# A change to a kernel

A Trainium2 kernel in Tile. Each change is traced through the code before it is run; then its result is given, and at the end why.

## The inputs

From the reference program:

~~~python
kernel_name = 'mk_gnn_preln_d1_gnn_r8_42dbf4'
_drawn_inputs = setup_inputs
def setup_inputs(seed: int=0):
    np.random.seed(seed)
    _w = jnp.asarray
    def _rec_inputs():
        import jax
        import jax.numpy as jnp
        _gk = jax.random.key(seed)
        x = -0.0003713 + 1 * jax.random.normal(jax.random.fold_in(_gk, 1), (12500, 128), jnp.float32)
        src = jax.random.randint(jax.random.fold_in(_gk, 2), (200000,), 0, 12500, jnp.int32)
        dst = jax.random.randint(jax.random.fold_in(_gk, 3), (200000,), 0, 12500, jnp.int32)
        _o = jnp.argsort(dst, stable=True)
        src = src[_o]
        dst = dst[_o]
        edge_weight = jax.random.uniform(jax.random.fold_in(_gk, 12), (200000,), jnp.float32, 0.0, 0.999999)
        return (x, src, dst, edge_weight)
    x, src, dst, edge_weight = _rec_inputs()
    def _L0_gnn_setup():
        import jax
        import jax.numpy as jnp
        import numpy as np
        N = 12500
        D = 128
        M = 200000
        TOPK = 16
        DECAY_LAMBDA = 1.0
        key = jax.random.key(seed)
        ks = jax.random.split(key, 7)
        scale = 1.0 / np.sqrt(D)
        return {'node_feats': jax.random.normal(ks[0], (N, D), jnp.float32), 'edge_index': jax.random.randint(ks[1], (2, M), 0, N, dtype=jnp.int64), 'edge_dt': jax.random.uniform(ks[2], (M,), jnp.float32), 'W_self': jax.random.normal(ks[3], (D, D), jnp.float32) * scale, 'W_msg': jax.random.normal(ks[4], (D, D), jnp.float32) * scale, 'W_Q': jax.random.normal(ks[5], (D, D), jnp.float32) * scale, 'W_K': jax.random.normal(ks[6], (D, D), jnp.float32) * scale}
    _L0_gnn_all = _L0_gnn_setup()
    _L0_gnn_in = {k: v for k, v in _L0_gnn_all.items() if k in ('W_self', 'W_msg', 'W_Q', 'W_K')}
    del _L0_gnn_all
    return {'x': x, 'src': src, 'dst': dst, 'edge_weight': edge_weight, 'L0_gnn_W_self': _L0_gnn_in['W_self'], 'L0_gnn_W_msg': _L0_gnn_in['W_msg'], 'L0_gnn_W_Q': _L0_gnn_in['W_Q'], 'L0_gnn_W_K': _L0_gnn_in['W_K']}
def setup_inputs(seed=0):
    import zlib
    import numpy as np
    out = dict(_drawn_inputs(seed))
    spreads = {}
    factors = {}
    for name, (base, spread) in spreads.items():
        noise = np.random.default_rng([zlib.crc32(name.encode()), seed]).standard_normal(out[name].shape)
        drawn = base * np.exp(spread * noise) if base else spread * noise
        out[name] = jnp.asarray(drawn.astype(out[name].dtype))
    for name, factor in factors.items():
        out[name] = (out[name] * factor).astype(out[name].dtype)
    return out
~~~

## The kernel

This version passes the check below. Parts that the changes do not touch are left out, as marked.

~~~python
import math
from contextlib import ExitStack
import concourse.bass as bass
import concourse.tile as tile
from concourse import mybir
from concourse.bass import ds
from concourse.masks import make_identity
from concourse._compat import with_exitstack
F32 = mybir.dt.float32
BF16 = mybir.dt.bfloat16
I32 = mybir.dt.int32
U32 = mybir.dt.uint32
U8 = mybir.dt.uint8
AF = mybir.ActivationFunctionType
# ... lines 15 to 20 stand in the diff
EPS = 1e-5
NEG = -(2.0 ** 120)
FLOOR = -(2.0 ** 119)
GC = 12
NQ = 4
QC = GC // NQ
QN = P // NQ
SQ = 32
HALO = 64
QE = QC * P
HW = QE + HALO
WB = -(-HW // P)
CPR = 14
GPR = 2
MID = QN // 2 - 1
# ... lines 36 to 44 stand in the diff
    return ap.unsqueeze(2).to_broadcast([ap.shape[0], ap.shape[1], n])
def upper(ap):
    return ap.bitcast(BF16).rearrange("p (n two) -> p n two", two=2)[:, :, 1]
@with_exitstack
def gnn_layer(
# ... lines 50 to 56 left out
    w_msg: bass.AP,
    w_q: bass.AP,
    w_k: bass.AP,
    out: bass.AP,
):
# ... lines 62 to 74 stand in the diff
    RR = -(-CH // CPR)
    RF = M // RW
    REM = M - RF * RW
    assert RR <= P and RF > 1 and (REM == 0 or REM >= P)
    CW = max(GC * (G + 1), RR * CPR)
    DW = GPR * GC * P
    DR = -(-G // GPR)
    DL = HALO + DW + P
    DF = M // DW
# ... lines 84 to 105 stand in the diff
    a_qk = const.tile([P, P], F32, name="a_qk")
    wselfT = const.tile([P, P], F32, name="wselfT")
# ... lines 108 to 115 stand in the diff
    own = [min(GC, CH - GC * g) for g in range(G)]
# ... lines 117 to 123 stand in the diff
                in_offset=bass.IndirectOffsetOnAxis(ap=index(j), axis=0))
        return d
    AT_ONCE = 32
# ... lines 127 to 129 left out
    def gathers_begun(n, behind=None):
        for _ in range(n):
            g, j = begun.pop(0)
            d = gather(g, j, j + 1, lambda j: idx_all[:, GC * g + j:GC * g + j + 1], x if g < RAW else h_tab)
            if behind is not None:
                tc.add_manual_dep(d.ins, behind.ins.name, SYNC, reason="behind a step of the beginning")
    def mm(*args, **how):
        pe["last"] = nc.tensor.matmul(*args, **how)
    def turn(*args):
        pe["last"] = nc.tensor.transpose(*args)
    def gather_behind(g, j):
        if j < own[g]:
            d = gather(g, j, j + 1, lambda j: idx_all[:, GC * g + j:GC * g + j + 1])
            tc.add_manual_dep(d.ins, pe["last"].ins.name, SYNC, reason="behind a product")
    def row_stats(pool, rows, n, name, between=lambda: None):
        st = pool.tile([rows.shape[0], n, 6], F32, bufs=1, name=f"st{name}")
        for t in range(n):
            if t == 3:
                between()
            nc.vector.bn_stats(st[:, t, :], rows[:, t, :])
        (m0, v0), (m1, v1) = ((st[:, :, k], st[:, :, k + 1]) for k in (1, 4))
        sm = pool.tile([rows.shape[0], n], F32, bufs=1, name=f"sm{name}")
        dm = pool.tile([rows.shape[0], n], F32, bufs=1, name=f"dm{name}")
        rs = pool.tile([rows.shape[0], n], F32, bufs=1, name=f"rs{name}")
        nc.vector.tensor_sub(dm, m0, m1)
        nc.vector.tensor_add(sm, m0, m1)
        nc.vector.scalar_tensor_tensor(dm, dm, D / 4.0, dm, op0=OP.mult, op1=OP.mult)
        nc.vector.tensor_add(rs, v0, v1)
        nc.vector.tensor_add(rs, rs, dm)
        nc.vector.tensor_scalar(rs, rs, 1.0 / D, EPS, op0=OP.mult, op1=OP.add)
        nc.scalar.sqrt(rs, rs)
        return rs, sm
    norms = []
    def normed(rows, n0, n1, rs, sm):
        if n0 == 0:
            nc.vector.reciprocal(rs, rs)
            nc.vector.scalar_tensor_tensor(sm, sm, -0.5, rs, op0=OP.mult, op1=OP.mult)
        for t in range(n0, n1):
            norms.append(nc.scalar.activation(rows[:, t, :], rows[:, t, :], AF.Relu, bias=sm[:, t:t + 1],
                                              scale=rs[:, t:t + 1]))
            n = len(norms)
            if 9 <= n <= HT and n % 3 == 0:
                gathers_begun(1, norms[-1])
    def raw_stats(g):
# ... lines 174 to 180 stand in the diff
    HP = largest_divisor(N, P)
    HT = N // HP
    sizes, left = [], HT
    for n in (5, 10, 20, 25, 25, 15):
        sizes.append(min(n, left))
        left -= sizes[-1]
    sizes = [n for n in sizes + [left] if n]
    cuts = [(a, b) for a, b in ((0, HP - HP % 16), (HP - HP % 16, HP)) if a < b]
    by_part = lambda a: a[0:N, :].rearrange("(p t) d -> p t d", t=HT)
    with tc.tile_pool(name="edges", bufs=1) as ep, ExitStack() as stage:
# ... lines 191 to 201 stand in the diff
            return [(p, q) for p, q in ((a, m), (m, b)) if p < q]
        def load_rows(t, a):
            for p0, p1 in sixteens(0, RF):
                nc.sync.dma_start(t[p0:p1, 0:RW], a[p0 * RW:p1 * RW].rearrange("(p c) -> p c", c=RW))
            if REM:
                nc.sync.dma_start(t[RF:RF + 1, 0:REM], a[RF * RW:M].rearrange("(p c) -> p c", p=1))
                nc.sync.dma_start(t[RF:RF + 1, REM:RW], a[0:RW - REM].rearrange("(p c) -> p c", p=1))
        def to_columns(rows, lo, put):
            for j0 in range(0, CPR, 4):
                j1 = min(j0 + 4, CPR)
                pt = bank("t", 2)
                for j in range(j0, j1):
                    nc.tensor.transpose(pt[:, (j - j0) * RR:(j - j0 + 1) * RR],
                                        rows[:, lo + j * P:lo + (j + 1) * P], ident[0:RR, 0:RR])
                put(lambda t: t[:, j0:j1, :],
                    pt[:, 0:(j1 - j0) * RR].rearrange("e (j p) -> e j p", p=RR))
        load_rows(src_r, src)
        nc.sync.dma_start(b_i[:, 1:UV], bass.AP(dst.tensor, dst.offset + QE - 1, [[QE, 1], [QE, UV - 1]]))
        make_identity(nc, ident)
        nc.gpsimd.iota(nvec, pattern=[[0, 1]], base=0, channel_multiplier=1,
# ... lines 222 to 227 stand in the diff
                nc.sync.dma_start(dst_r[p0:p1, :],
                                  bass.AP(dst.tensor, dst.offset + p0 * DW - HALO, [[DW, p1 - p0], [1, DL]]))
            nc.sync.dma_start(dst_r[DK:DK + 1, 0:HALO + M - DK * DW],
                              dst[DK * DW - HALO:M].rearrange("(p c) -> p c", p=1))
        xs, t = [], 0
        for i, n in enumerate(sizes):
            xg = prep.tile([HP, n, D], F32, name=f"xg{i}")
            for a, b in cuts:
# ... lines 236 to 258 stand in the diff
        nc.vector.tensor_copy(src_f[:, 4 * P:], src_r[:, 4 * P:RW])
# ... lines 260 to 272 stand in the diff
        dst_f = dst_r.bitcast(F32)
        near = m_r[:, :, 0, :]
        def lanes_made():
            for t in qh:
# ... lines 277 to 286 left out
            nc.vector.tensor_scalar(mid, nmod, -float(MID), None, op0=OP.add)
            of_part = form[:, 0:2 * NQ].rearrange("p (k c) -> p k c", c=2)
            nc.vector.tensor_scalar(of_part[:, :, 0], lane, mid, 2.0 * BIG, op0=OP.mult, op1=OP.mult)
            nc.vector.tensor_scalar(of_part[:, :, 1], lane, -BIG, None, op0=OP.mult)
# ... lines 291 to 303 stand in the diff
                c = HALO + QE * w
                nc.vector.tensor_scalar(near[:, w, :], dst_f[:, c:c + HW], dst_f[:, c - 1:c], float(MID + 1),
                                        op0=OP.subtract, op1=OP.subtract)
# ... lines 307 to 313 left out
        for i in range(len(xs)):
            if i + 1 < len(xs):
                stat[i + 1] = row_stats(prep, xs[i + 1][2], sizes[i + 1], f"x{i + 1}", lambda: between(i))
            else:
# ... lines 318 to 323 stand in the diff
        pw = bank("m", 2)
        nc.tensor.matmul(pw[:, 0:P], lhsT=ws[0], rhs=ws[1], start=True, stop=True)
        nc.tensor.transpose(pw[:, P:2 * P], ws[2], ident)
        nc.tensor.transpose(pw[:, 2 * P:3 * P], ws[3], ident)
        raw_normed(0)
        nc.scalar.mul(a_qk, pw[:, 0:P], 1.0 / math.sqrt(D))
        nc.scalar.copy(wselfT, pw[:, P:2 * P])
        nc.scalar.copy(wmsgT, pw[:, 2 * P:3 * P])
# ... lines 332 to 343 stand in the diff
                                       op0=OP.add, op1=OP.is_gt, accum_out=fell)
        spill = ep.tile([DR, NW], F32, name="spill")
        ends_at = lambda c: dst_f[:, c:c + DW - QE + 1:QE]
        c = HALO + QE
# ... lines 348 to 372 stand in the diff
        total = rows_pool.tile([1, 1], F32, name="total")
        nc.vector.tensor_reduce(total, pb[0:1, 0:4], axis=AX.X, op=OP.add)
        nc.vector.tensor_scalar(any_i, total, 1.0, None, op0=OP.min)
        nc.vector.tensor_scalar(uns, pb[0:1, 1:2], 1.0, None, op0=OP.min)
    later += [all_checked]
    def to_out(pool, po, hT_cols, agg, rden, x_t):
        agn = pool.tile([P, D], F32, name="agn")
        nc.scalar.activation(agn, agg, AF.Copy, scale=rden)
        nc.tensor.transpose(po[:, 0:P], agn, ident)
        aggT = pool.tile([P, P], F32, name="aggT")
# ... lines 383 to 388 left out
    def softmax_rest(pool, v16):
# ... lines 390 to 395 left out
        nc.scalar.activation(e16, v16, AF.Exp, bias=nm, accum_out=den)
        rden = pool.tile([P, 1], F32, name="rden")
        nc.vector.tensor_scalar(rden, den, 0.25, None, op0=OP.max)
# ... lines 399 to 440 stand in the diff
                    T[g]["hd"] = win.tile([P, GC, D], F32, name="hd", bufs=2)
# ... lines 442 to 452 stand in the diff
                a, b = SQ * (k // 4), SQ * (k % 4)
# ... lines 454 to 476 stand in the diff
            T[g]["v16"] = v16 = win.tile([P, TOPK], F32, name="v16")
            T[g]["nm"] = nm = win.tile([P, 1], F32, name="nm")
            nc.vector.max(v16[:, 0:8], ps)
            nc.vector.tensor_scalar(nm, v16[:, 0:1], CUT, -1.0, op0=OP.max, op1=OP.mult)
        def first_out(g):
            T[g]["rest"] = rest = win.tile([P, HW], F32, name="rest")
            nc.vector.match_replace(rest, T[g]["v16"][:, 0:8], T[g]["ps"][:, 0:HW], LOW)
        def second(g):
            nc.vector.max(T[g]["v16"][:, 8:16], T[g]["rest"])
        def second_out(g):
            nc.vector.match_replace(T[g]["rest"], T[g]["v16"][:, 8:16], T[g]["rest"], LOW)
        def exps(g):
            ps = T[g]["ps"][:, 0:HW]
            nc.scalar.activation(ps, ps, AF.Exp, bias=T[g]["nm"])
        def weights(g):
            T[g]["den"] = den = win.tile([P, 1], F32, name="den")
# ... lines 493 to 686 stand in the diff
    GP = largest_divisor(M // GR, P)
    GE = GR * GP
    NCHUNK = M // GE
    NB = NT + 1
    assert NCHUNK * GE == M and NB <= P
    with tc.tile_pool(name="gen", bufs=1) as gen, tc.If(nc.values_load(
            any_i[0:1, 0:1], min_val=0, max_val=1,
            skip_runtime_bounds_check_because="0 or 1") > 0):
        iot = gen.tile([P, TOPK + GE], F32, name="iot")
        nc.gpsimd.iota(iot, pattern=[[1, TOPK + GE]], base=0, channel_multiplier=0,
                       allow_small_or_imprecise_dtypes=True)
# ... lines 698 to 705 left out
        nc.gpsimd.iota(nid_g, pattern=[[P, NT]], base=0, channel_multiplier=1,
                       allow_small_or_imprecise_dtypes=True)
# ... lines 708 to 710 left out
        CP = largest_divisor(M, P)
# ... lines 712 to 716 left out
        count = gen.tile([CP, NB], F32, name="gcount")
# ... lines 718 to 720 left out
        pb = bank("m", 2)
        nc.tensor.matmul(pb[0:1, 0:NB], lhsT=ones[0:CP, :], rhs=count, start=True, stop=True)
        row = gen.tile([1, 4, NT + 1], F32, name="grow")
# ... lines 724 to 726 left out
        nc.vector.tensor_scalar(spread, uns, float(NCHUNK), 1.0, op0=OP.mult, op1=OP.add)
# ... lines 728 to 732 left out
        nc.vector.tensor_scalar(chi, chi, float(NCHUNK), None, op0=OP.min)
# ... lines 734 to 749 left out
        def chunk(k):
            k = nc.s_assert_within(k, 0, NCHUNK - 1,
                                   skip_runtime_bounds_check_because="the loop ends at NCHUNK or before")
# ... lines 753 to 762 left out
            hs = gen.tile([GP, GR, D], F32, name="ghs")
            nc.sync.dma_start(hs, h_edges[ds(k * GE, GE), :].rearrange("(c p) d -> p c d", p=GP))
            pt = bank("t", 2)
            for c in range(GR):
                nc.scalar.activation(hs[:, c, :], hs[:, c, :], AF.Copy, scale=dec[:, c:c + 1])
# ... lines 768 to 774 stand in the diff
            nc.vector.tensor_add(cand[:, TOPK:], ps[:, 0:GE], mask)
            nc.vector.tensor_copy(csrc[:, TOPK:], srcb)
# ... lines 777 to 791 left out
        def known(field, T, most, engines=None):
            more = {} if engines is None else {"engines": engines}
            return nc.values_load(rows_i[0:1, field, ds(T, 1)], min_val=0, max_val=most,
                                  skip_runtime_bounds_check_because="clamped above", **more)
        with tc.For_i(0, NT, 1) as T:
            n0 = known(0, T, N - P)
            nc.vector.tensor_copy(nid_t, nid_g[:, ds(T, 1)])
            h_r = gen.tile([P, D], F32, name="gh_r")
# ... lines 800 to 829 left out
def kernel(**inputs):
# ... lines 831 to 837 left out
    for name in _INS:
        a = _np.ascontiguousarray(inputs[name])
        arrays[f"in_{name}_dram"] = a
        args.append(nc.dram_tensor(f"in_{name}_dram", a.shape, _mybir.dt.from_np(a.dtype), kind="ExternalInput").ap())
    shape = arrays["in_x_dram"].shape
    args.append(nc.dram_tensor("out_0_dram", shape, F32, kind="ExternalOutput").ap())
# ... lines 844 to 847 left out
~~~

## The check

Each version is built for the chip and then run in the instruction-level simulator with its race detector on. The run must end, and the outputs must be finite and agree with the reference within bounds. A version can fail by a data race, a semaphore race, a deadlock, NaN or inf, wrong values, a read of memory that it has not written, or a refusal by the build. The simulator fills memory that was never written with NaN and refuses most reads of bytes that still belong to an earlier tile. Tile gives a tile its slot at its first write; tiles of one tag take their slots in the order in which the code first writes them, while other ready work may be reordered; a deadlock over slots is found when the kernel is built. The race detector takes semaphore waits and drains, with what follows from them, as order. Queue order serves between TensorE's matmuls and transposes, except in the row-tile case below; on another engine it does not order a compute instruction's write after an earlier compute instruction's read, whatever the distance. It also counts as data races, when nothing orders them, two engines on one PSUM bank and 32-partition quadrant, reads included; two matmuls from different row tiles of one tiling mode into one bank and quadrant; and two Pool instructions in which different Q7 cores both read or both write the same 16 partitions, the cores being counted from each operand's start partition. A wait on an engine's compute instruction covers its earlier compute instructions. Most reads of SBUF or PSUM bytes last written under another tensor's name are refused, padding included.

## Change 1, to the kernel above

~~~diff
--- before.py
+++ after.py
@@ -15,6 +15,7 @@
 OP = mybir.AluOpType
 AX = mybir.AxisListType
 SP = mybir.EngineType.SP
+ACT = mybir.EngineType.Activation
 PSUM = bass.MemoryType.PSUM
 P = 128
 TOPK = 16
@@ -36,9 +37,14 @@
 BIG = 2.0 ** 110
 CUT = -(2.0 ** 109)
 LOW = -(2.0 ** 126)
-TAIL = 3
-XT = 1024
 RAW = 5
+HB = 10
+SG = 2
+BN = 512
+BT = BN // P
+REACH = 64
+MQ = REACH + QN // 2
+MA = 2 * REACH + QN
 def largest_divisor(n, most):
     return max(d for d in range(1, most + 1) if n % d == 0)
 def bc(ap, n):
@@ -62,13 +68,15 @@
     nc = tc.nc
     N, D = x.shape
     (M,) = src.shape
-    assert D == P and N >= XT and M < 1 << 24
+    assert D == P and N >= BN and M < 1 << 24
     NT = -(-N // P)
     LAST = N - (NT - 1) * P
     CH = -(-M // P)
     G = -(-CH // GC)
-    assert G > TAIL + 2
-    U, TU = NQ * G, NQ * TAIL
+    U = NQ * G
+    NL = N * QE // M
+    assert NL * M == N * QE
+    NB = -(-N // BN)
     assert (CH - GC * (G - 1)) % QC == 0
     UV = -(-M // QE)
     RW = CPR * P
@@ -84,22 +92,22 @@
     DK = DF if M > DF * DW else DF - 1
     NW = GPR * NQ
     assert DR <= P and DK > 1 and DK * DW + P <= M and DK == DR - 1
+    RG = 4
+    assert DR * GPR % RG == 0
     const = ctx.enter_context(tc.tile_pool(name="const", bufs=1))
     dram = ctx.enter_context(tc.tile_pool(name="dram", bufs=1, space=bass.MemoryType.DRAM))
     psum = ctx.enter_context(tc.tile_pool(name="psum", bufs=1, space=PSUM))
-    h_tab = dram.tile([N + P, D], F32, name="h_tab")
-    x_end = dram.tile([XT + P, D], F32, name="x_end")
+    h_tab = dram.tile([N, D], F32, name="h_tab")
     m_rows = dram.tile([DR * GPR, NQ * 2 * HW], BF16, name="m_rows")
     h_edges = dram.tile([M, D], F32, name="h_edges")
     def bank(tag, bufs):
         return psum.tile([P, 512], F32, tag=tag, bufs=bufs, name=tag)
     ident = const.tile([P, P], F32, name="ident")
     ones = const.tile([P, 1], F32, name="ones")
-    quarters = const.tile([1, NQ, P], F32, name="quarters")
     nvec = const.tile([P, 1], F32, name="nvec")
     nmod = const.tile([P, 1], F32, name="nmod")
     apart = const.tile([2 * NQ + 1, P], BF16, name="apart")
-    rels = [const.tile([2 * NQ + 1, HW], BF16, name=f"rels{i}") for i in range(2)]
+    rels = [const.tile([2 * NQ + 1, RG * HW], BF16, name=f"rels{i}") for i in range(2)]
     qh = [const.tile([P, NQ * (P + QN)], F32, name=f"qh{i}") for i in range(3)]
     wt = [const.tile([P, WB * P], F32, name=f"wt{i}") for i in range(2)]
     wT = [const.tile([P, WB * P], F32, name=f"wT{i}") for i in range(2)]
@@ -108,8 +116,7 @@
     wmsgT = const.tile([P, P], F32, name="wmsgT")
     idx_all = const.tile([P, CW], I32, name="idx_all")
     dec_all = const.tile([P, CW], F32, name="dec_all")
-    idxo = const.tile([P, TAIL], I32, name="idxo")
-    row_i = const.tile([1, 2, U], I32, name="row_i")
+    row_i = const.tile([1, U], I32, name="row_i")
     any_i = const.tile([1, 1], I32, name="any_i")
     uns = const.tile([1, 1], F32, name="uns")
     rows_pool = ctx.enter_context(tc.tile_pool(name="rows", bufs=1))
@@ -117,7 +124,7 @@
     T = [{} for _ in range(G)]
     def gather(g, j0, j1, index, table=h_tab):
         if j0 == 0:
-            T[g]["hs"] = rows_pool.tile([P, GC, D], F32, name="hs", bufs=8)
+            T[g]["hs"] = rows_pool.tile([P, GC, D], F32, name="hs", bufs=HB)
         for j in range(j0, j1):
             d = nc.gpsimd.indirect_dma_start(
                 out=T[g]["hs"][:, j, :], out_offset=None, in_=table[0:N, :],
@@ -174,7 +181,21 @@
         T[g]["raw"] = row_stats(rows_pool, T[g]["hs"], own[g], f"r{g % 2}")
     def raw_normed(g):
         normed(T[g]["hs"], 0, own[g], *T[g]["raw"])
-    zpad = rows_pool.tile([P, D], F32, name="zpad")
+    B = [{} for _ in range(NB)]
+    tiles_of = lambda b: -(-(min(N, BN * (b + 1)) - BN * b) // P)
+    def block_loaded(into, table, b):
+        n = min(N, BN * (b + 1)) - BN * b
+        full = n // P
+        if full:
+            nc.sync.dma_start(into[:, 0:full, :],
+                              table[BN * b:BN * b + P * full, :].rearrange("(t p) d -> p t d", p=P))
+        if n > P * full:
+            nc.sync.dma_start(into[0:n - P * full, full, :], table[BN * b + P * full:BN * b + n, :])
+    def load_h(b, table=h_tab):
+        B[b]["hb"] = hb = rows_pool.tile([P, BT, D], F32, name="hb", bufs=2)
+        if BN * (b + 1) > N:
+            nc.vector.memset(hb, 0.0)
+        block_loaded(hb, table, b)
     later = []
     order = ctx.enter_context(ExitStack())
     order.enter_context(tc.manual_schedule())
@@ -191,11 +212,12 @@
         prep = stage.enter_context(tc.tile_pool(name="prep", bufs=1))
         src_r = ep.tile([RR, RW], I32, name="src_r")
         dst_r = ep.tile([DR, DL], I32, name="dst_r")
-        ew_r = ep.tile([RR, RW], F32, name="ew_r")
+        ew_r = src_r.bitcast(F32)
         m_r = ep.tile([DR, NW, 2, HW], BF16, name="m_r")
         b_i = ep.tile([1, U], I32, name="b_i")
         bad = ep.tile([P, 4], F32, name="bad")
-        row = ep.tile([1, 4, U + 1], F32, name="row")
+        row = ep.tile([1, 2, U + 1], F32, name="row")
+        line = ep.tile([1, UV], F32, name="line")
         ws = [ep.tile([P, P], F32, name=f"w{k}_sb") for k in range(4)]
         def sixteens(a, b):
             m = b - (b - a) % 16
@@ -222,6 +244,8 @@
                        allow_small_or_imprecise_dtypes=True)
         nc.gpsimd.iota(dst_r, pattern=[[1, DL]], base=1 << 21, channel_multiplier=0)
         nc.gpsimd.memset(dst_r[0:1, 0:HALO], -1)
+        nc.gpsimd.iota(line, pattern=[[NL, UV]], base=0, channel_multiplier=0,
+                       allow_small_or_imprecise_dtypes=True)
         def load_dst():
             nc.sync.dma_start(dst_r[0:1, HALO:DL], dst[0:DW + P].rearrange("(p c) -> p c", p=1))
             for p0, p1 in sixteens(1, DK):
@@ -236,23 +260,18 @@
                 nc.sync.dma_start(xg[a:b], by_part(x)[a:b, t:t + n, :])
             xs.append((t, n, xg))
             t += n
+            if i == 2:
+                load_h(0, x)
             if i == 3:
                 load_dst()
-            if i == 4:
-                load_rows(ew_r, ew)
         for t, w in zip(ws, (w_q, w_k, w_self, w_msg)):
             nc.sync.dma_start(t, w)
         nc.vector.memset(ones, 1.0)
-        nc.vector.memset(quarters, 0.0)
-        for k in range(NQ):
-            nc.vector.memset(quarters[:, k, QN * k:QN * (k + 1)], 1.0)
         for t in rels:
             nc.vector.memset(t, 1.0)
-        nc.vector.memset(zpad, 0.0)
         nc.vector.memset(bad, 0.0)
         nc.vector.memset(row, 0.0)
         nc.vector.memset(row[:, 0, UV:U + 1], float(N))
-        nc.vector.memset(row_i[:, 1, :], 0)
         nc.vector.memset(dec_all[:, RR * CPR:CW], 0.0)
         src_f = src_r.bitcast(F32)[:, 0:RW]
         nc.vector.tensor_copy(src_f[:, 0:4 * P], src_r[:, 0:4 * P])
@@ -260,13 +279,14 @@
         by_chunk = lambda t: t[:, 0:RR * CPR].rearrange("e (p j) -> e j p", j=CPR)
         to_columns(src_f, 0, lambda at, p: nc.vector.tensor_copy(at(by_chunk(idx_all)), p))
         gathers_begun(12)
+        load_rows(ew_r, ew)
         stat = {0: row_stats(prep, xs[0][2], sizes[0], "x0")}
         def finish(i):
             t0, n, xg = xs[i]
             normed(xg, 0, n, *stat[i])
             for a, b in cuts:
                 nc.sync.dma_start(by_part(h_tab)[a:b, t0:t0 + n, :], xg[a:b])
-        first, used, count = row[:, 0, 0:U], row[:, 1, 0:U], row[:, 2, 0:U]
+        first, count = row[:, 0, 0:U], row[:, 1, 0:U]
         side = ep.tile([P, NQ + 1], F32, name="side")
         lane = ep.tile([P, NQ], F32, name="lane")
         form = ep.tile([P, 2 * NQ + 1], F32, name="form")
@@ -291,13 +311,9 @@
             nc.vector.scalar_tensor_tensor(form[:, 2 * NQ:2 * NQ + 1], mid, -BIG, mid, op0=OP.mult, op1=OP.mult)
         def firsts_made():
             nc.vector.tensor_scalar(row[:, 0, 1:UV], b_i[:, 1:UV], 1.0, None, op0=OP.add)
-            nc.vector.tensor_copy(used, first)
             nc.vector.tensor_sub(count, row[:, 0, 1:U + 1], first)
-            nc.vector.tensor_scalar(row[:, 1, 0:U - TU], row[:, 0, 0:U - TU], float(N - QN), None, op0=OP.min)
-            nc.vector.tensor_copy(row_i[:, 0, :], used)
-            nc.vector.tensor_scalar(row[:, 3, 0:TU], row[:, 0, U - TU:U], float(-(N - XT)), 0.0,
-                                    op0=OP.add, op1=OP.max)
-            nc.vector.tensor_copy(row_i[:, 1, U - TU:U], row[:, 3, 0:TU])
+            nc.vector.tensor_copy(row_i, first)
+            nc.vector.tensor_sub(line, row[:, 0, 0:UV], line)
         def nears_begun():
             nc.vector.tensor_copy(dst_f, dst_r)
             for w in range(NW):
@@ -318,6 +334,7 @@
                 raw_stats(0)
                 finish(i)
         gathers_begun(len(begun), norms[-1])
+        block0 = row_stats(rows_pool, B[0]["hb"], BT, "b0")
         raw_stats(1)
         nc.scalar.activation(m_r[:, :, 1, :], near, AF.Square)
         nc.sync.dma_start(m_rows.rearrange("(r g) c -> r (g c)", g=GPR), m_r.rearrange("r w k c -> r (w k c)"))
@@ -332,12 +349,11 @@
         pb = bank("m", 2)
         nc.tensor.transpose(pb[0:2 * NQ + 1, 0:P], form, ident)
         nc.scalar.copy(apart, pb[0:2 * NQ + 1, 0:P])
-        for k, of in enumerate((used, count)):
-            ends = of[:, U - TU:U].rearrange("o (t h) -> o h t", h=NQ)
-            for h in range(NQ):
-                nc.tensor.matmul(pb[:, P + TAIL * k:P + TAIL * (k + 1)], lhsT=quarters[:, h, :], rhs=ends[:, h, :],
-                                 start=(h == 0), stop=(h == NQ - 1))
+        normed(B[0]["hb"], 0, BT, *block0)
         raw_normed(1)
+        decays = []
+        to_columns(ew_r, 0, lambda at, p: decays.append(
+            nc.scalar.activation(at(by_chunk(dec_all)), p, AF.Exp, scale=-1.0)))
         fell = ep.tile([DR, 1], F32, name="fell")
         drops = src_r.bitcast(BF16)[0:DR, 0:DW]
         nc.vector.scalar_tensor_tensor(drops, dst_f[:, HALO - 1:HALO - 1 + DW], 0.0, dst_f[:, HALO:HALO + DW],
@@ -348,25 +364,15 @@
         nc.vector.tensor_tensor(spill, ends_at(c - 1), ends_at(c + HALO), op=OP.is_equal)
         nc.vector.tensor_reduce(bad[0:DR, 2:3], spill, axis=AX.X, op=OP.add)
         nc.vector.tensor_copy(bad[0:DR, 1:2], fell)
-        bb = rows_pool.tile([P, 2, TAIL], F32, name="bb")
-        nc.vector.tensor_copy(bb, pb[:, P:P + 2 * TAIL].rearrange("p (a g) -> p a g", a=2))
-        decays = []
-        to_columns(ew_r, 0, lambda at, p: decays.append(
-            nc.scalar.activation(at(by_chunk(dec_all)), p, AF.Exp, scale=-1.0)))
         flags = ep.tile([1, 4], F32, name="flags")
         nc.vector.tensor_reduce(flags[:, 0:1], count, axis=AX.X, op=OP.max)
         nc.vector.tensor_scalar(flags[:, 0:1], flags[:, 0:1], float(QN - 1), None, op0=OP.is_gt)
-        nc.vector.tensor_scalar(flags[:, 1:2], row[:, 0, U - TU:U - TU + 1], float(N - XT), None, op0=OP.is_lt)
-        nc.vector.tensor_scalar(flags[:, 2:3], row[:, 0, U - TU - 1:U - TU], float(N - QN), None, op0=OP.is_gt)
-        nc.vector.tensor_reduce(bad[0:1, 3:4], flags[:, 0:3], axis=AX.X, op=OP.add)
+        nc.vector.tensor_tensor(line, line, line, op=OP.mult)
+        nc.vector.tensor_reduce(flags[:, 1:2], line, axis=AX.X, op=OP.max)
+        nc.vector.tensor_scalar(flags[:, 1:2], flags[:, 1:2], (REACH + 0.5) ** 2, None, op0=OP.is_gt)
+        nc.vector.tensor_reduce(bad[0:1, 3:4], flags[:, 0:2], axis=AX.X, op=OP.add)
         badc = rows_pool.tile([P, 4], F32, name="badc")
         nc.vector.tensor_copy(badc, bad)
-        t0 = ep.tile([P, TAIL], F32, name="t0")
-        t1 = ep.tile([P, TAIL], F32, name="t1")
-        nc.vector.tensor_scalar(t0, bb[:, 1, :], nmod, float(1 << 20), op0=OP.is_le, op1=OP.mult)
-        nc.vector.tensor_scalar(t1, bb[:, 0, :], nmod, None, op0=OP.add)
-        nc.vector.tensor_add(t1, t1, t0)
-        nc.vector.tensor_copy(idxo, t1)
     def all_checked():
         pb = bank("t", 2)
         nc.tensor.matmul(pb[0:1, 0:4], lhsT=ones, rhs=badc, start=True, stop=True)
@@ -399,42 +405,55 @@
         nc.vector.reciprocal(rden, rden)
         return top, e16, rden
     with tc.tile_pool(name="win", bufs=2) as win:
-        po = bank("o", 1)
-        def starts(g, row, n, most):
+        starts = {}
+        def starts_known(g):
+            n = min(SG, G - g)
+            valid = min(NQ * n, UV - NQ * g)
             _, found = nc.values_load_multi_w_load_instructions(
-                row_i[0:1, row, NQ * g:NQ * (g + n)], engines=[SP], min_val=0, max_val=most,
-                skip_runtime_bounds_check_because="clamped above")
+                row_i[0:1, NQ * g:NQ * g + valid], engines=[ACT], min_val=0, max_val=N,
+                skip_runtime_bounds_check_because="nodes' numbers")
             for k, st in enumerate(found):
-                T[g + k // NQ]["start", row, k % NQ] = st
-        def load_nodes(g):
-            k = G - TAIL
-            if g < k and g % 2 == 0:
-                starts(g, 0, min(2, k - g), N - QN)
-            if g >= k and (g - k) % 2 == 0:
-                starts(g, 0, min(2, G - g), N)
-            T[g]["h_r"] = rows_pool.tile([P, D], F32, name="h_r", bufs=3)
-            for h in range(NQ):
-                nc.sync.dma_start(T[g]["h_r"][QN * h:QN * (h + 1), :], h_tab[ds(T[g]["start", 0, h], QN), :])
-        def load_x(g):
-            k = G - TAIL
-            if g >= k and (g - k) % 2 == 0:
-                starts(g, 1, min(2, G - g), XT)
-            T[g]["x_t"] = rows_pool.tile([P, D], F32, name="x_t", bufs=6)
-            for h in range(NQ):
-                rows = x[ds(T[g]["start", 0, h], QN), :] if g < k else x_end[ds(T[g]["start", 1, h], QN), :]
-                nc.sync.dma_start(T[g]["x_t"][QN * h:QN * (h + 1), :], rows)
+                starts[NQ * g + k] = st
+        def at_window(u, base, cols):
+            st = nc.s_assert_within(starts[u] - base, 0, cols - QN, skip_runtime_bounds_check_because="told by line")
+            return ds(st, QN)
+        windows = lambda g: own[g] // QC
+        def h_turned(b):
+            B[b]["ph"] = po = bank("o", 2)
+            for t in range(tiles_of(b)):
+                turn(po[:, t * P:(t + 1) * P], B[b]["hb"][:, t, :], ident)
+        def h_out(b):
+            n = tiles_of(b) * P
+            B[b]["hT"] = win.tile([P, BN], F32, name="hT", bufs=4)
+            nc.scalar.copy(B[b]["hT"][:, 0:n], B[b]["ph"][:, 0:n])
+        def q_made(b):
+            n = tiles_of(b) * P
+            B[b]["pq"] = po = bank("o", 2)
+            mm(po[:, 0:n], lhsT=a_qk, rhs=B[b]["hT"][:, 0:n], start=True, stop=True)
+        def q_window(b):
+            if "q" not in B[b]:
+                B[b]["q"] = win.tile([P, MQ + BN + MQ], F32, name="qw", bufs=4)
+            return B[b]["q"]
+        def q_out(b):
+            n = tiles_of(b) * P
+            po = B[b]["pq"]
+            nc.scalar.copy(q_window(b)[:, MQ:MQ + n], po[:, 0:n])
+            if b:
+                nc.scalar.copy(q_window(b - 1)[:, MQ + BN:], po[:, 0:MQ])
+            if b + 1 < NB:
+                nc.scalar.copy(q_window(b + 1)[:, 0:MQ], po[:, BN - MQ:BN])
+        def placed(g):
+            if g % SG == 0:
+                starts_known(g)
+            for h in range(windows(g)):
+                u = NQ * g + h
+                b = (NL * u + QN // 2) // BN
+                nc.scalar.copy(qh[g % 3][:, (P + QN) * h:(P + QN) * h + QN],
+                               B[b]["q"][:, at_window(u, BN * b - MQ, MQ + BN + MQ)])
         def load_rels(g):
-            nc.sync.dma_start(rels[g % 2][0:2 * NQ, :], m_rows[g, :].rearrange("(k c) -> k c", k=2 * NQ))
-        def h_turned(g):
-            turn(po[:, 0:P], T[g]["h_r"], ident)
-        def h_out(g):
-            T[g]["hT"] = win.tile([P, P], F32, name="hT", bufs=7)
-            nc.scalar.copy(T[g]["hT"], po[:, 0:P])
-        def q_made(g):
-            mm(po[:, P:2 * P], lhsT=a_qk, rhs=T[g]["hT"], start=True, stop=True)
-        def q_out(g):
-            nc.scalar.copy(qh[g % 3].rearrange("d (h n) -> d h n", h=NQ)[:, :, 0:QN],
-                           po[:, P:2 * P].rearrange("d (h n) -> d h n", h=NQ))
+            if g % RG == 0:
+                nc.sync.dma_start(rels[g // RG % 2][0:2 * NQ, :].rearrange("k (g c) -> k g c", g=RG),
+                                  m_rows[g:g + RG, :].rearrange("g (k c) -> k g c", k=2 * NQ))
         def scaled(g, *js):
             for j in js:
                 if j == 0:
@@ -442,11 +461,13 @@
                 if j < own[g]:
                     nc.scalar.activation(T[g]["hd"][:, j, :], T[g]["hs"][:, j, :], AF.Copy,
                                          scale=dec_all[:, GC * g + j:GC * g + j + 1])
+        def turned_begun(g):
+            T[g]["hdT"] = win.tile([P, GC * P + HALO], F32, name="hdT", bufs=3)
+            if g == G - 1:
+                nc.vector.memset(T[g]["hdT"][:, own[g] * P:own[g] * P + HALO], 0.0)
         def edges_turned(g, *ks):
             if 0 in ks:
-                T[g]["hdT"] = win.tile([P, GC * P + HALO], F32, name="hdT", bufs=2)
-                if g == G - 1:
-                    nc.vector.memset(T[g]["hdT"][:, own[g] * P:own[g] * P + HALO], 0.0)
+                turned_begun(g)
             n = own[g]
             into = T[g]["hdT"][:, 0:n * P].rearrange("p (c e) -> p c e", e=P)
             for k in ks:
@@ -454,23 +475,21 @@
                 nc.vector.transpose(into[b:b + SQ, :, a:a + SQ], T[g]["hd"][a:a + SQ, 0:n, b:b + SQ])
         def edges_by_turns(g, c):
             if c == 0:
-                T[g]["hdT"] = win.tile([P, GC * P + HALO], F32, name="hdT", bufs=2)
-                if g == G - 1:
-                    nc.vector.memset(T[g]["hdT"][:, own[g] * P:own[g] * P + HALO], 0.0)
+                turned_begun(g)
             n = min(4, own[g] - c)
             pt = bank("t", 2)
             for k in range(n):
                 turn(pt[:, k * P:(k + 1) * P], T[g]["hd"][:, c + k, :], ident)
-            nc.vector.tensor_copy(T[g]["hdT"][:, c * P:(c + n) * P], pt[:, 0:n * P])
+            (nc.scalar.copy if c == 4 else nc.vector.tensor_copy)(T[g]["hdT"][:, c * P:(c + n) * P], pt[:, 0:n * P])
         def edges_over(g):
-            nc.scalar.copy(T[g - 1]["hdT"][:, GC * P:], T[g]["hdT"][:, 0:HALO])
-        windows = lambda g: own[g] // QC
-        def nodes_apart(g):
+            if g:
+                nc.scalar.copy(T[g - 1]["hdT"][:, GC * P:], T[g]["hdT"][:, 0:HALO])
+        def scores(g):
             T[g]["ps"] = ps = bank("s", 2)
-            mm(ps[:, 0:HW], lhsT=apart, rhs=rels[g % 2], start=True, stop=False)
-        def scores(g, h):
-            if h < windows(g):
-                mm(T[g]["ps"][:, 0:HW], lhsT=qh[g % 3][:, P * h:P * (h + 1)],
+            r = rels[g // RG % 2][:, HW * (g % RG):HW * (g % RG + 1)]
+            mm(ps[:, 0:HW], lhsT=apart, rhs=r, start=True, stop=False)
+            for h in range(windows(g)):
+                mm(ps[:, 0:HW], lhsT=qh[g % 3][:, P * h:P * (h + 1)],
                    rhs=T[g]["hdT"][:, QE * h:QE * h + HW], start=False, stop=(h == windows(g) - 1))
         def best_begun(g):
             ps = T[g]["ps"][:, 0:HW]
@@ -493,194 +512,232 @@
             nc.vector.scalar_tensor_tensor(wt[g % 2][:, 0:HW], T[g]["rest"], LOW, T[g]["ps"][:, 0:HW],
                                            op0=OP.is_equal, op1=OP.mult, accum_out=den)
         def one_over_sum(g):
-            T[g]["rden"] = rden = win.tile([P, 1], F32, name="rden", bufs=4)
+            T[g]["rden"] = rden = win.tile([P, 1], F32, name="rden")
             nc.vector.tensor_scalar(rden, T[g]["den"], 0.25, None, op0=OP.max)
             nc.vector.reciprocal(rden, rden)
+        def shares(g):
+            T[g]["diag"] = win.tile([P, P], F32, name="diag")
+            nc.scalar.activation(T[g]["diag"], ident, AF.Copy, scale=T[g]["rden"])
         def weights_turned(g):
             T[g]["pw"] = pw = bank("t", 2)
             for k in range(WB):
-                turn(pw[:, k * P:(k + 1) * P], wt[g % 2][:, k * P:(k + 1) * P], ident)
+                mm(pw[:, k * P:(k + 1) * P], lhsT=wt[g % 2][:, k * P:(k + 1) * P], rhs=T[g]["diag"],
+                   start=True, stop=True)
         def weights_out(g):
             nc.scalar.copy(wT[g % 2], T[g]["pw"])
-        def sums(g, *ks):
-            n = windows(g)
-            rows = T[g]["hs"].rearrange("p (h c) d -> p h c d", c=QC)
-            for k in ks:
-                if k == 0:
-                    T[g]["pa"] = bank("m", 2)
-                into = T[g]["pa"].rearrange("p (h d) -> p h d", d=P)
-                w = wT[g % 2][:, k * P:(k + 1) * P]
-                if k < QC:
-                    mm(into[:, 0:n, :], lhsT=w, rhs=rows[:, 0:n, k, :], start=(k == 0), stop=(k == QC - 1 and n < NQ))
-                elif n == NQ:
-                    mm(into[:, 0:n - 1, :], lhsT=w[0:HALO, :], rhs=rows[0:HALO, 1:n, 0, :], start=False, stop=False)
-                    mm(into[:, n - 1, :], lhsT=w[0:HALO, :], rhs=T[g + 1]["hs"][0:HALO, 0, :], start=False, stop=True)
+        def sums(g):
+            T[g]["pa"] = pa = bank("m", 2)
+            for h in range(windows(g)):
+                over = QC * (h + 1) < own[g] or g + 1 < G
+                for k in range(QC + over):
+                    j, n = QC * h + k, P if k < QC else HALO
+                    rows = T[g]["hs"][0:n, j, :] if j < own[g] else T[g + 1]["hs"][0:n, 0, :]
+                    mm(pa[:, QN * h:QN * (h + 1)], lhsT=rows, rhs=wT[g % 2][0:n, k * P + QN * h:k * P + QN * (h + 1)],
+                       start=(k == 0), stop=(k == QC + over - 1))
         def sums_out(g):
-            pa = T[g]["pa"]
-            T[g]["agn"] = agn = win.tile([P, D], F32, name="agn")
             for h in range(windows(g)):
-                r = slice(QN * h, QN * (h + 1))
-                nc.scalar.activation(agn[r, :], pa[r, h * P:(h + 1) * P], AF.Copy, scale=T[g]["rden"][r, :])
-            for h in range(windows(g), NQ):
-                nc.vector.memset(agn[QN * h:QN * (h + 1), :], 0.0)
-        def agg_turned(g):
-            turn(po[:, 3 * P:4 * P], T[g]["agn"], ident)
-        def agg_out(g):
-            T[g]["aggT"] = win.tile([P, P], F32, name="aggT")
-            nc.scalar.copy(T[g]["aggT"], po[:, 3 * P:4 * P])
-        def products(g):
-            mm(po[:, 2 * P:3 * P], lhsT=T[g]["hT"], rhs=wselfT, start=True, stop=False)
-            mm(po[:, 2 * P:3 * P], lhsT=T[g]["aggT"], rhs=wmsgT, start=False, stop=True)
-        def output(g):
-            T[g]["o"] = o = win.tile([P, D], F32, name="o", bufs=4)
-            nc.vector.scalar_tensor_tensor(o, po[:, 2 * P:3 * P], 0.0, T[g]["x_t"], op0=OP.max, op1=OP.add)
-        def store(g, h):
-            if g < G - TAIL:
-                nc.sync.dma_start(out[ds(T[g]["start", 0, h], QN), :], T[g]["o"][QN * h:QN * (h + 1), :])
-            elif h == NQ - 1:
-                k = g - (G - TAIL)
-                nc.gpsimd.indirect_dma_start(
-                    out=out[:, :], out_offset=bass.IndirectOffsetOnAxis(ap=idxo[:, k:k + 1], axis=0),
-                    in_=T[g]["o"], in_offset=None, bounds_check=N - 1, oob_is_err=False)
+                u = NQ * g + h
+                for b in range(NB):
+                    if BN * b - REACH - QN < NL * u < BN * (b + 1) + REACH:
+                        if "sum" not in B[b]:
+                            B[b]["sum"] = win.tile([P, MA + BN + MA], F32, name="sum", bufs=3)
+                        nc.scalar.copy(B[b]["sum"][:, at_window(u, BN * b - MA, MA + BN + MA)],
+                                       T[g]["pa"][:, QN * h:QN * (h + 1)])
+        def load_x(b):
+            B[b]["x"] = xb = win.tile([P, BT, D], F32, name="xb")
+            if BN * (b + 1) > N:
+                nc.vector.memset(xb, 0.0)
+            block_loaded(xb, x, b)
+        def products(b):
+            B[b]["po"] = po = bank("o", 2)
+            for t in range(tiles_of(b)):
+                c = slice(t * P, (t + 1) * P)
+                mm(po[:, c], lhsT=B[b]["hT"][:, c], rhs=wselfT, start=True, stop=False)
+                mm(po[:, c], lhsT=B[b]["sum"][:, MA + t * P:MA + (t + 1) * P], rhs=wmsgT, start=False, stop=True)
+        def output(b):
+            n = tiles_of(b)
+            B[b]["o"] = o = win.tile([P, BT, D], F32, name="o")
+            nc.vector.scalar_tensor_tensor(o[:, 0:n, :], B[b]["po"][:, 0:n * P].rearrange("p (t d) -> p t d", d=D), 0.0,
+                                           B[b]["x"][:, 0:n, :], op0=OP.max, op1=OP.add)
+        def store(b):
+            o = B[b]["o"]
+            n = min(N, BN * (b + 1)) - BN * b
+            full = n // P
+            if full:
+                nc.sync.dma_start(out[BN * b:BN * b + P * full, :].rearrange("(t p) d -> p t d", p=P), o[:, 0:full, :])
+            if n > P * full:
+                nc.sync.dma_start(out[BN * b + P * full:BN * b + n, :], o[0:n - P * full, full, :])
         def at(g, stage, *args):
             if 0 <= g < G:
                 stage(g, *args)
-        for i in range(-3, G - 3):
-            at(i + 3, load_nodes)
-            at(i + 1, load_rels)
-            at(i, load_x)
-            if i == 8:
-                nc.sync.dma_start(h_tab[N:N + P, :], zpad)
-                nc.sync.dma_start(x_end[XT:XT + P, :], zpad)
-                nc.sync.dma_start(x_end[0:XT, :], x[N - XT:N, :])
-            def more(*js):
-                if i >= 0 and i + RAW + 1 < G:
-                    for j in js:
-                        gather_behind(i + RAW + 1, j)
-            def edges(p, *ks):
-                more(2 * p)
+        need_q = [-(-(BN * b - REACH - QN + 1 - NL * (NQ - 1)) // (NL * NQ)) for b in range(NB)]
+        full_at = [min(G, -(-(BN * (b + 1) + REACH) // (NL * NQ))) - 1 for b in range(NB)]
+        def blocks(stage, when, i):
+            for b in range(NB):
+                if when[b] == i:
+                    stage(b)
+        load_rels(0)
+        h_turned(0)
+        h_out(0)
+        q_made(0)
+        q_out(0)
+        LAST_I = G - 7
+        for i in range(-2, LAST_I + 1):
+            if i + 2 >= RG:
+                at(i + 2, load_rels)
+            blocks(load_h, [None] + need_q[1:], i + 4)
+            blocks(load_x, full_at, i - 5)
+            blocks(store, full_at, i - 8)
+            def more(a, b):
+                if i + HB // 2 > RAW:
+                    for j in range(a, min(b, own[i + HB // 2])):
+                        gather_behind(i + HB // 2, j)
+            def edges(*ks):
                 at(i + 1, edges_turned, *ks)
-                at(i + 2, scaled, 2 * p, 2 * p + 1)
-            at(i, nodes_apart)
-            at(i - 1, second)
-            at(i - 1, exps)
-            edges(0, 0, 1, 2)
-            at(i, scores, 0)
-            more(1)
-            at(i - 2, sums_out)
-            at(i - 3, store, 3)
-            at(i - 1, second_out)
-            edges(1, 3, 4, 5)
-            at(i, scores, 1)
-            at(i - 2, agg_turned)
-            more(3)
-            at(i - 2, agg_out)
-            at(i - 1, weights)
-            edges(2, 6, 7, 8)
-            at(i - 1, one_over_sum)
+            blocks(q_out, [None] + need_q[1:], i + 1)
+            blocks(h_out, [None] + need_q[1:], i + 2)
+            at(i + 2, scaled, 0, 1)
+            at(i - 2, best_begun)
+            at(i - 1, scores)
+            more(0, 4)
+            edges(0, 1)
+            at(i - 2, first_out)
+            edges(2, 3)
+            at(i - 2, exps)
+            at(i - 2, second)
+            at(i - 3, weights_turned)
+            more(4, 8)
+            edges(4, 5)
+            at(i + 2, scaled, 2, 3, 4)
+            at(i - 2, second_out)
+            edges(6, 7)
+            at(i + 2, scaled, 5, 6)
             if i + 1 > 0:
                 at(i + 1, edges_over)
-            at(i, scores, 2)
-            at(i - 2, products)
-            more(5)
-            at(i - 1, weights_turned)
-            edges(3, 9, 10)
-            at(i - 1, weights_out)
-            at(i, scores, 3)
-            more(7)
-            at(i - 2, output)
-            at(i - 2, store, 0)
-            at(i, best_begun)
-            edges(4, 11, 12, 13)
-            at(i + 2, h_turned)
-            at(i - 1, sums, 0)
-            more(9)
-            at(i - 1, sums, 1)
-            at(i + 2, h_out)
-            at(i - 2, store, 1)
-            at(i, first_out)
-            edges(5, 14, 15)
-            at(i + 2, q_made)
-            at(i - 1, sums, 2)
-            more(11)
-            at(i - 1, sums, 3)
-            at(i + 2, q_out)
-            at(i - 2, store, 2)
+            at(i - 5, sums_out)
+            at(i - 2, weights)
+            at(i - 4, sums)
+            more(8, 12)
+            edges(8, 9)
+            at(i - 2, one_over_sum)
+            at(i + 2, scaled, 7, 8)
+            edges(10, 11)
+            at(i - 2, shares)
+            at(i, placed)
+            edges(12, 13)
+            at(i + 2, scaled, 9, 10, 11)
+            edges(14, 15)
+            at(i - 3, weights_out)
+            blocks(h_turned, [None] + need_q[1:], i + 3)
+            blocks(q_made, [None] + need_q[1:], i + 2)
+            blocks(products, full_at, i - 6)
+            blocks(output, full_at, i - 7)
             if i in range(-1, RAW - 3):
                 raw_stats(i + 3)
                 raw_normed(i + 3)
             if i > 0 and later:
                 later.pop(0)()
-        a, b, c, d = range(G - 4, G)
-        def searched(g):
-            best_begun(g)
-            first_out(g)
-            exps(g)
-        def weighed(g):
-            second(g)
-            second_out(g)
-            weights(g)
-            one_over_sum(g)
-        def summed(g):
-            weights_turned(g)
-            weights_out(g)
-            sums(g, *range(WB))
-        def put_out(g):
-            agg_turned(g)
-            agg_out(g)
-            products(g)
-            output(g)
-            for h in range(NQ):
-                store(g, h)
-        load_rels(c)
-        for g in (b, c, d):
-            load_x(g)
-        store(a - 2, NQ - 1)
-        exps(a)
-        sums_out(a - 1)
-        nodes_apart(b)
-        for h in range(NQ - 1):
-            scores(b, h)
-        load_rels(d)
-        edges_by_turns(c, 0)
-        weighed(a)
-        edges_over(c)
-        edges_by_turns(c, 4)
-        scores(b, NQ - 1)
-        put_out(a - 1)
-        edges_by_turns(c, 8)
-        searched(b)
-        summed(a)
-        h_turned(d)
-        h_out(d)
-        nodes_apart(c)
-        for h in range(NQ - 1):
-            scores(c, h)
-        q_made(d)
-        q_out(d)
-        scaled(d, *range(own[d]))
-        edges_by_turns(d, 0)
-        edges_over(d)
-        scores(c, NQ - 1)
-        weighed(b)
-        sums_out(a)
-        searched(c)
-        put_out(a)
-        summed(b)
-        nodes_apart(d)
-        for h in range(NQ):
-            scores(d, h)
-        weighed(c)
-        searched(d)
-        sums_out(b)
-        summed(c)
-        put_out(b)
-        weighed(d)
-        sums_out(c)
-        summed(d)
-        put_out(c)
-        sums_out(d)
-        put_out(d)
+        g = lambda k: G - k
+        gather(g(1), 0, own[g(1)], lambda j: idx_all[:, GC * g(1) + j:GC * g(1) + j + 1])
+        def searched(k):
+            best_begun(g(k))
+            first_out(g(k))
+            exps(g(k))
+            second(g(k))
+            second_out(g(k))
+            weights(g(k))
+            one_over_sum(g(k))
+            shares(g(k))
+        def summed(k):
+            weights_turned(g(k))
+            weights_out(g(k))
+            sums(g(k))
+        def written(k):
+            sums_out(g(k))
+            for b in range(NB):
+                if LAST_I - 5 < full_at[b] <= g(k) and "done" not in B[b]:
+                    B[b]["done"] = True
+                    if "x" not in B[b]:
+                        load_x(b)
+                    if "po" not in B[b]:
+                        products(b)
+                    if "o" not in B[b]:
+                        output(b)
+                    store(b)
+        def turned(k):
+            for c in range(0, own[g(k)], 4):
+                edges_by_turns(g(k), c)
+            edges_over(g(k))
+        for b in range(NB):
+            if LAST_I - 8 < full_at[b] <= LAST_I - 5:
+                if "x" not in B[b]:
+                    load_x(b)
+                if "po" not in B[b]:
+                    products(b)
+                if "o" not in B[b]:
+                    output(b)
+                store(b)
+                B[b]["done"] = True
+        load_x(NB - 1)
+        for b in range(1, NB):
+            if need_q[b] > LAST_I + 1:
+                for key, stage in (("hb", load_h), ("ph", h_turned), ("hT", h_out), ("pq", q_made)):
+                    if key not in B[b]:
+                        stage(b)
+                q_out(b)
+        for k in range(5, 0, -1):
+            load_rels(g(k))
+        scores(g(7))
+        searched(8)
+        written(11)
+        sums(g(10))
+        turned(5)
+        scaled(g(4), *range(GC))
+        placed(g(6))
+        scores(g(6))
+        summed(9)
+        written(10)
+        searched(7)
+        summed(8)
+        written(9)
+        turned(4)
+        scaled(g(3), *range(GC))
+        placed(g(5))
+        scores(g(5))
+        searched(6)
+        summed(7)
+        written(8)
+        searched(5)
+        summed(6)
+        written(7)
+        turned(3)
+        scaled(g(2), *range(GC))
+        placed(g(4))
+        scores(g(4))
+        summed(5)
+        written(6)
+        searched(4)
+        turned(2)
+        placed(g(3))
+        scores(g(3))
+        summed(4)
+        written(5)
+        searched(3)
+        placed(g(2))
+        placed(g(1))
+        scaled(g(1), *range(GC))
+        turned(1)
+        scores(g(2))
+        scores(g(1))
+        summed(3)
+        written(4)
+        searched(2)
+        written(3)
+        summed(2)
+        searched(1)
+        written(2)
+        summed(1)
+        written(1)
     assert not later
     order.close()
     GR = 4
@@ -768,7 +825,7 @@
                 nc.tensor.transpose(pt[:, c * GP:(c + 1) * GP], hs[:, c, :], ident[0:GP, 0:GP])
             hdT = gen.tile([P, GE], F32, name="ghdT")
             nc.scalar.copy(hdT, pt[:, 0:GE])
-            ps = bank("o", 1)
+            ps = bank("o", 2)
             nc.tensor.matmul(ps[:, 0:GE], lhsT=gT, rhs=hdT, start=True, stop=True)
             mask = gen.tile([P, GE], BF16, name="gmask")
             nc.vector.tensor_scalar(mask, dstb, nid_t, NEG, op0=OP.not_equal, op1=OP.mult)
~~~

### Trace

1. Hunks in order.
 - Constants: ACT, HB=10, SG=2, BN=512, BT=4, REACH=64, MQ=80, MA=160.
 - NL, NB and U replace the tail arithmetic.
 - h_tab shrinks to N rows. rels holds four groups. quarters, idxo, x_end and zpad go.
 - hs goes to ten slots. B, block_loaded and load_h (tag hb) are new.
 - ew_r aliases src_r. row has two fields. line is added.
 - The ew load moves behind the index gathers.
 - firsts_made and the flags are rewritten. Block 0 is normalized from x.
 - The main loop moves to 512-node blocks: hT, qw, sum, xb, o, diag, and bank "o" with two buffers.
 - Queries are read, and sums written, at register offsets on ACT.
 - The tail is rewritten. The general path takes "o" with two buffers.

2. Numbers. CH=1563, G=131, own[130]=3, so windows(130)=1. UV=521. NL=12500·384/200000=24, exact. NB=25. Block 24 has 12500−12288=212 nodes, so tiles_of(24)=2, which is 256 columns. DR·GPR=132 is divisible by 4. The later `NB = NT + 1` rebinds the name only after every block closure has been called.

3. ew_r over src_r. `load_rows(ew_r, ew)` follows to_columns(src_f) in program order, and it is a bitcast of the same tile. `drops` then follows to_columns(ew_r). Its 3072 bf16 values take 6144 bytes, inside 7168. The order is by tracked dependencies, so nothing is read early.

4. Query window bounds. b=(24u+16)//512, so with st within 64 of 24u, `starts[u] - base` runs from 0 to 639. The limit is 672−32=640. Is the right margin written in time? need_q[b] is the first g with 24(4g+3)+96 > 512b. q_out(b) runs at i=need_q−1 and placed(g) at i=g. need_q[1]=ceil(345/96)=4, so q_out(1) is at i=3, before placed(4). For block 24, columns 80..335 are written, and a read ends at 12500−12288+80+32=324 at most. Reads below column 80 of block 0 would need st<0. Closed.

5. Could the data leave REACH? The deviation of `first` has a standard deviation of about 14 nodes in the middle, against 64. Counts per window are about 24, with a spread near 1.2, against 31. The bounds hold.

6. Rotation. hdT has three slots: edges(i+1) takes the slot of i−2, whose scores ran at iteration i−1. hs(i+5) takes the slot of i−5, whose last sums (i−5) were traced at i−1. hT(b+4) is written near i=5.33b+17.6, and products(b) runs near 5.33b+11. rels for 128..131 overwrites the buffer of 120..123 after scores(123) in the loop. These fit.

7. Banks. The tags t, s, m and o take two each, making eight in what is printed. In the tail, scores(g(6)) comes after searched(8), so two "s" banks are live. summed(7) comes after written(9), so two "m" banks. "o" carries one query chain and one product chain. No third bank is asked for.

8. xb order in the tail. `load_x(NB - 1)` comes before load_x(22) and load_x(23), with two slots. Does block 23 need the slot that block 24 holds? Block 22's output in written(8) frees the other slot before written(3) loads block 23. Slots come from a free pool, so no cycle appears.

9. Space at the beginning, approximate bytes: const 40,300; rows 66,700 (hs 61,440, hb 4,096); ep 45,400; prep 54,800. The total is about 207,200 against about 212,800. Some lines are left out, so this is likely, not proved. The change itself adds about 3.2 KB net: hs +12,288, hb +4,096, rels +5,376, line +2,112, less ew, row, quarters, row_i, h_r, x_t and zpad. In the main loop, win is smaller than ep plus prep.

10. The sum tile, written only here: `nc.scalar.copy(B[b]["sum"][:, at_window(...)], T[g]["pa"][...])`, 32 columns at st−(512b−160). A middle block: node 512b lies in a window with 24u ≥ 512b−95, which passes `BN * b - REACH - QN < NL * u`. Consecutive windows start at most 31 nodes apart, so every column of a full block is covered. Block 0 starts at st=0, column 160. Both of these close.

11. Is block 24 covered? Its last writer is u=520, since `windows(130)` is 1. st there is dst[199679]+1, near 12480 and at most 12500. The copy ends at node st+31, which is at most 12531 and about 12511 in practice. products(24) runs t=0 and t=1: `lhsT=B[b]["sum"][:, MA + t * P:MA + (t + 1) * P]`. With t=1 this reads columns 288..415, which are nodes 12416..12543. Nodes from about 12512 to 12543, some 32 columns, have no writer in this tile.

12. Does another line fill them? `nc.vector.memset(hb, 0.0)` and `nc.vector.memset(xb, 0.0)` cover the other two partial tiles of block 24. No memset names sum, and the tile is created only inside sums_out. With three slots it takes bytes last written as an earlier block's sum tile, block 21 under rotation. The matmul reads them as the stationary operand, and there is no narrowing to 212 columns: `tiles_of(b)` rounds up. The store discards those rows, but the read itself happens.

13. Is that read reached? full_at[24]=min(131,134)−1=130, so written(1) calls products(24) unconditionally at the end of the tail. The condition `LAST_I - 5 < full_at[b] <= g(k)` is 119<130≤130.

14. Remaining places. Softmax scaling now comes through diag: lhsT=wt and rhs=diag give the weights turned and scaled, and shares precedes weights_turned. sums opens one group per 32 columns and ends it before the next start flag, so the bits cleared over the bank by each start do no harm. For g=130, `over` is false, so T[131] is never touched.

15. Weighing. Slots, banks, query windows and arithmetic hold. The space total is the main uncertainty before the run. On every schedule and for any st up to 12500, products of the last block should read sum columns that this tile never received, still owned by an earlier tile. The forecast is a refused read near the end of the run.

Verdict before the run: it reads memory that it has not written, or goes out of bounds (chance of passing: 9 in 100).

### Result

The version read memory that it had not written, or went out of bounds.

~~~text
RuntimeError: Attempt to read data for sbuf tensor sum_18498 (id: 1415) accessed memory that's potentially conflicting with
  - sum_16748 (line 543, id: 1279)
~~~

## Trying a fix

Steps 11 to 13 found it. sum_18498 (id 1415) is block 24's tile, sum_16748 (id 1279, line 543) block 21's, three slots earlier; products(24) reads the columns no window wrote. The partial block's tile needs zeros at its creation, as hb and xb get.

~~~diff
--- before.py
+++ after.py
@@ -542,4 +542,6 @@
                         if "sum" not in B[b]:
                             B[b]["sum"] = win.tile([P, MA + BN + MA], F32, name="sum", bufs=3)
+                            if BN * (b + 1) > N:
+                                nc.vector.memset(B[b]["sum"], 0.0)
                         nc.scalar.copy(B[b]["sum"][:, at_window(u, BN * b - MA, MA + BN + MA)],
                                        T[g]["pa"][:, QN * h:QN * (h + 1)])
~~~

The memset is the first write of block 24's sum tile and covers all 832 columns, so the second product reads zeros past the last window. Tile orders it before the ACT copies and after block 21's last use. No space is added. Full blocks are covered by their windows, and little of the tail comes after products(24). A later fault, hidden so far, is the remaining risk. Chance of passing: 86 in 100.

The patched version passed the check.

The run confirms that block 24's second product no longer reads an earlier tile's bytes, and that nothing hidden behind it fails the check; the patched version was not run on a chip. The patch cures the fault and keeps the whole change. It gives up little: block 24's first copies on ACT wait for one memset. The message shows two sum tiles but no blocks; 24 and 21 are a reading of it. The printed lines show no other tile with this slip.

## Why change 1 failed

The rule comes from the check: most reads of bytes that still belong to an earlier tile are refused, this matmul's included, whether or not their result is kept. Before the change, `sums_out` gave every row of `agn` a value, with a memset for the windows a short group lacks.

Only the checker objects (not run on a chip). The Trainium skill's TensorE page gives a matmul as `lhsT.T @ rhs`, so a stale column reaches only its own output row, and `store` keeps `o[0:n - P * full, full, :]`, 84 rows, ending at node 12499. The memset makes the read defined, but changes no row that is stored.

The trace in hindsight. Steps 11 to 13 decided it, and they hold: the columns read for t=1, the last node written, and the call in written(1). Step 12's "block 21 under rotation" rests on how the pool hands out slots; the message shows an earlier `sum` tile without naming its block. Step 9 rested partly on left-out lines; the failing run reached the simulator's read check, so the space total is settled. The pass of the patched version settles for the simulator the doubts of steps 6, 7 and 8 over slots, banks and xb order. Step 12 noted that the rows are discarded, which bears on the chip, not on the check.

To carry over. When work is regrouped into blocks whose last one is partial, compare the columns a rounded-up tile count reads with those the data-placed copies write, for every tile of that block. Here `hb` and `xb` were cleared and `sum` was not.
